# A change to a kernel

A Trainium2 kernel in raw Bass. Each change is traced through the code before it is run; then its result is given, and at the end why.

## The inputs

From the reference program:

~~~python
kernel_name = 'mk_seq_postln_d2_jaxref_r4_d88a14'
~~~

The reference program's inputs, by name, type and shape:

~~~text
L0_attn_x: float32 [4, 2048, 256]
L0_attn_Wq: float32 [256, 256]
L0_attn_bq: float32 [256]
L0_attn_Wk: float32 [256, 256]
L0_attn_bk: float32 [256]
L0_attn_Wv: float32 [256, 256]
L0_attn_bv: float32 [256]
L0_attn_Wo: float32 [256, 256]
L0_attn_bo: float32 [256]
L0_attn_orf: float32 [64, 16]
L0_ffn_w_gate: float32 [704, 256]
L0_ffn_w_up: float32 [704, 256]
L0_ffn_w_down: float32 [256, 704]
L1_attn_wq: float32 [256, 256]
L1_attn_wk_a: float32 [64, 256]
L1_attn_wk_b: float32 [256, 64]
L1_attn_wv_a: float32 [64, 256]
L1_attn_wv_b: float32 [256, 64]
L1_attn_wo: float32 [256, 256]
L1_ffn_w_router: float32 [256, 8]
L1_ffn_wi: float32 [8, 256, 1024]
L1_ffn_wo: float32 [8, 1024, 256]
~~~

## The kernel

This version passes the check below. Parts that the changes do not touch are left out, as marked.

~~~python
from collections import Counter
from contextlib import ExitStack
from itertools import chain
import numpy as np
import concourse.bass as bass
from concourse import mybir
F32 = mybir.dt.float32
BF16 = mybir.dt.bfloat16
I32 = mybir.dt.int32
U32 = mybir.dt.uint32
ALU = mybir.AluOpType
ACT = mybir.ActivationFunctionType
AX = mybir.AxisListType.X
P = 128
NT = 64
D = 256
CH = 16
EPS_LN = 1e-5
RAISE = 2.0 ** 22
LEAST = 1.5 * RAISE
SLOTS = 1280
BIG = 16385.0
CAP = 160
ORDER = "SSMMSSVB"
START = 20
# ... lines 26 to 42 stand in the diff
    stats = None
    for c in chunks:
# ... lines 45 to 51 stand in the diff
            yield [("num", C, ht)]
        yield []
        for g in range(2):
            yield [("o", C, g)] + ([("st0", C)] if g else [])
        stats = C
    yield []
# ... lines 58 to 68 stand in the diff
            yield [("pt", b, c, k)]
        yield ([("pl", *divmod(4 * b + c + 1, 4))] if b and 4 * b + c + 1 < 16 else []) + [("pa", b, c)]
        yield [("px", b, c)]
        for w in "qk":
            for ht in range(2):
                yield [("pp", b, c, w, ht)]
# ... lines 75 to 133 left out
def together(plan, *streams):
    streams = list(streams)
    while streams:
        for s in list(streams):
            units = next(s, None)
            if units is None:
                streams.remove(s)
            else:
                plan += units
def woven(plan, *streams):
    at = [0.0] * len(streams)
    while True:
        k = min(range(len(streams)), key=lambda n: at[n])
        at[k] += 1.0 / streams[k][1]
        units = next(streams[k][0], None)
        if units is not None:
            plan += units
        elif k == 0:
            return
def make_plan():
    plan, prepared, ready, rows, bg = [], set(), set(), set(), []
# ... lines 155 to 166 left out
    def maxima():
        pend, carry, age = [], [], 0
        for n in range(16):
            for qc in range(4):
                for i in range(4):
                    for q in range(4):
                        for h in range(2):
                            age += 1
                            if age in (4, 8) and pend:
                                carry.append(pend.pop(0))
                            yield carry + [("M", n, qc, i, q, h), ("MR", n, qc, i, q, h)]
                            carry = []
                    if qc == 3 and n < 15:
                        while groups[n + 1][0] not in prepared:
                            background()
                        carry.append(("fm", n + 1, i))
# ... lines 183 to 185 left out
        yield carry + pend
    mx = maxima()
    def maximum():
        units = next(mx, None)
        if units:
# ... lines 191 to 206 stand in the diff
        units = next(side, None)
        if units:
            plan.extend(units)
            prepared.update(u[1] for u in units if u[0] == "prepared")
            if 0 in prepared:
                plan.extend(("fm", 0, i) for i in range(4))
    side = prep_order(0)
    plan += [("qx", 0), ("xa", 0), ("qx", 1), ("xa", 1)]
    for T in range(-1, NT + 7):
        pair, last = T // 2 - 1, T - 4
        if T % 2 == 0:
            if 0 <= pair < NT // 2:
                plan.append(("qa", pair))
        elif 0 <= pair < NT // 2:
            plan.append(("qc", pair))
# ... lines 222 to 260 left out
    for step in range(1025):
# ... lines 262 to 302 left out
        for stages in (("oa",), ("ob", "oc"), ("od",), (), (), ("oe",), ("og",)):
# ... lines 304 to 330 left out
        self.eng, self.seen = eng, {}
    def wait_ge(self, sem, value):
        if self.seen.get(sem.name, 0) < value:
            self.eng.wait_ge(sem, value)
            self.seen[sem.name] = value
A_STAGES = ("S", "R1", "pt", "pa", "px", "pp", "pv")
D_STAGES = ("M", "fo", "r6", "r8", "im")
def program(nc, t, ctx):
    plan = make_plan()
    at, a_no, d_no = {}, {}, {}
    before = {s: {} for s in ("num", "o", "wt")}
    times = Counter()
    for step in plan:
        times[step[0]] += 1
        at[step] = times[step[0]]
# ... lines 346 to 349 left out
    def sb(name, shape, dt=F32):
# ... lines 351 to 353 left out
    def dram(name, shape, dt=F32):
        return nc.dram_tensor(name, shape, dt, kind="Internal").ap()
    ps = ctx.enter_context(nc.psum_tensor("ps", [P, 4096], F32))
    bank = lambda i, n=1: ps[:, 512 * i:512 * (i + n)]
    ident = sb("identity", [P, P])[:, :]
# ... lines 359 to 367 left out
    def take(name, shape, dt=F32):
# ... lines 369 to 377 left out
    flat = lambda v: v.rearrange("p a b -> p (a b)")
# ... lines 379 to 383 left out
    W, wxn, wc = (take(n, [P, 1536]) for n in ("W", "wxn", "wc"))
    wsc, wrs = (take(n, [P, 96]) for n in ("wsc", "wrs"))
    top[0] = mark0
    WT = {n: take(f"W{n}T", [P, 2, 256]) for n in "qkvo"}
    bqk = {n: take(f"b{n}", [P, 2]) for n in "qk"}
    bvo = {n: take(f"b{n}", [P, 256]) for n in "vo"}
    Wblk = take("Wblk", [P, 512])
    n8 = take("n8", [P, 8])
    nq = take("nq", [P, 2, 96])
# ... lines 393 to 396 left out
    xk = [take(f"xk{i}", [P, 2, 512]) for i in range(2)]
    xq_ = [take(f"xq_{i}", [P, 2, 512]) for i in range(2)]
    kT = [take(f"kT{i}", [P, 2, 512]) for i in range(2)]
    k2 = [take(f"k2{i}", [P, 2, 512]) for i in range(2)]
    qT = [take(f"qT{i}", [P, 2, 512]) for i in range(2)]
    q2 = take("q2", [P, 2, 512])
    va = [take(f"va{i}", [P, 4, 16, 32]) for i in range(2)]
    ns = [take(f"ns{i}", [P, 4, 16]) for i in range(2)]
    phi = [take(f"phi{i}", [P, 1024]) for i in range(3)]
# ... lines 406 to 540 left out
    eo = [dram(f"eo{g}", (SLOTS + 1, D)) for g in range(2)]
# ... lines 542 to 565 left out
    (ld_ident, ld_k, ld_v, ld_n, ld_orf, ld_q, ld_o, ld_selq, ld_w, ld_l1, ld_l2, ld_xc, ld_eb, ld_route, ld_rows, ld_at, ld_pk, ld_den) = (
        sem(n) for n in ("ld_ident", "ld_k", "ld_v", "ld_n", "ld_orf", "ld_q", "ld_o", "ld_selq", "ld_w", "ld_l1",
                         "ld_l2", "ld_xc", "ld_eb", "ld_route", "ld_rows", "ld_at", "ld_pk", "ld_den"))
    st_clear, st_x1, st_x2, st_parts, st_rd = (sem(n) for n in ("st_clear", "st_x1", "st_x2", "st_parts", "st_rd"))
    ld_x = [sem(f"ld_x{i}") for i in range(8)]
    ld_xk, ld_xq, ld_qk, st_er, ld_own, ld_gp = (
# ... lines 572 to 584 left out
    for step in plan:
        if step[0] in ("st0", "st1", "st2", "yp"):
            stats_at[step] = len(stats_at) + 1
        if step[0] in ("ap0", "ap2", "yn"):
            norm_at[step] = len(norm_at) + 1
        if step[0] in ("yw", "yp"):
            mix_at[step] = len(mix_at) + 1
    Q, QH = 5, 7
    def prepared(w, b):
# ... lines 594 to 599 stand in the diff
            return eng.matmul(out, a, b, start=start, stop=stop, skip_group_check=skip)
# ... lines 601 to 640 stand in the diff
                d = mm(bank(1 + ht), kT[C % 2][:, ht, j * P:(j + 1) * P], Wblk)
            d.then_inc(pe_phi, 1)
        def kv(n):
            C, j = divmod(n, 4)
            w.wait_ge(pool_phi, n + 1)
            w.wait_ge(dve_v, at["v", C, 1])
# ... lines 647 to 649 left out
            for G in range(4):
                for k in range(4):
                    h = 8 * (G // 2) + 2 * k + G % 2
                    d = mm(bank(3)[32 * k:32 * k + 32, 64 * G:64 * G + 64], va[C % 2][:, j, h, :], phi[n % 3][:, 64 * h:64 * h + 64],
                           first and G == 0, False, True)
            d.then_inc(pe_kv, 1)
        def kvt(b):
            w.wait_ge(act_kvs, b + 1)
            w.wait_ge(ld_ident, 16)
            w.wait_ge(act_kn, at["kn", 4 * b + 3])
            tr(bank(0)[:, 0:P], kvS[:, 0:P])
            tr(bank(0)[:, P:2 * P], kvS[:, P:2 * P]).then_inc(pe_kvt, 1)
        def wt(m, a):
            w.wait_ge(pool_wq, 4 * (m + 1))
            w.wait_ge(ld_ident, 16)
            w.wait_ge(act_wt, at["wt", m, a] - 1)
            w.wait_ge(dve_rec, before["num"]["wt", m, a])
            w.wait_ge(dve_o, before["o"]["wt", m, a])
            n = 64 if a == 5 else P
            for kt in range(2):
                if m == 2:
                    d = tr(bank(7)[0:n, kt * P:(kt + 1) * P], wxn[:, kt * 704 + a * P:kt * 704 + a * P + n])
                else:
                    d = tr(bank(7)[:, kt * P:kt * P + n], wxn[0:n, a * 256 + kt * P:a * 256 + (kt + 1) * P], n)
            d.then_inc(pe_wt, 1)
        def q(C, ht):
            i, b4 = C % 2, way_of(C)["banks"][0]
            w.wait_ge(ld_q, 32)
            w.wait_ge(ld_xq[i], 16 * (C // 2 + 1))
            if ht:
                w.wait_ge(act_q, at["q", C, 0])
            elif former(C) is not None:
# ... lines 682 to 687 stand in the diff
            b4 = way_of(C)["banks"][0]
            w.wait_ge(pool_q, at["q", C, 1])
            w.wait_ge(ld_n, 32)
            w.wait_ge(act_q, at["q", C, 1])
            mm(bank(b4)[0:96, :], nq[:, 0, :], way_of(C)["q2"][:, 0, :], True, False)
            mm(bank(b4)[0:96, :], nq[:, 1, :], way_of(C)["q2"][:, 1, :], False, True).then_inc(pe_nq, 1)
# ... lines 694 to 700 stand in the diff
                w.wait_ge(act_pq, at["pq", former(C), 1, 1])
            else:
                w.wait_ge(dve_phi, 64 if C else 0)
            for k in range(2):
                p = 2 * g + k
                mm(bank(b5 + k), Wblk[:, P * p:P * p + P], qT[i][:, ht, :], True, False)
            w.wait_ge(dve_nq, 3 * at["nq", C])
            w.wait_ge(pool_setup, 6)
            for k in range(2):
                d = mm(bank(b5 + k), selq[0:96, 4 * ht + 2 * g + k, :], way_of(C)["stk"][0:96, :], False, True)
            d.then_inc(pe_pq, 1)
        def num(C, ht):
# ... lines 713 to 715 left out
            w.wait_ge(pool_pq, at["pq", C, ht, 1])
            w.wait_ge(dve_kvt, C // 4 + 1)
            if ht:
                w.wait_ge(dve_rec, at["num", C, 0])
# ... lines 720 to 723 left out
            if b7 == 7:
                w.wait_ge(act_wt, before["wt"]["num", C, ht])
# ... lines 726 to 728 left out
            if ht:
                w.wait_ge(dve_at, at["num", C, 0])
            else:
                w.wait_ge(dve_nq, 3 * at["nq", C])
# ... lines 733 to 735 left out
        def o(C, g):
            b4, b5, b7 = way_of(C)["banks"]
            bb = (b7, b4)[g]
            w.wait_ge(dve_at, at["num", C, 1])
# ... lines 740 to 747 left out
        def phase1():
            w.wait_ge(dve_norm, CH)
# ... lines 750 to 812 left out
        def phase2():
# ... lines 814 to 859 left out
        def pv(b, c, j):
            w.wait_ge(act_A, a_of("pa", b, c))
            o = for_act("pv", b, c, j)
            mm(o[:, 0:256], lat[64:128, j * P:(j + 1) * P], wvb[64:128, :]).then_inc(pe_A, 1)
# ... lines 864 to 875 left out
        def S(n, st, i):
# ... lines 877 to 881 left out
            mm(o, KS[0:98, s, kt * P:(kt + 1) * P], QS[0:98, s, qc * 512:(qc + 1) * 512]).then_inc(pe_A, 1)
# ... lines 883 to 899 left out
        def r6(g):
# ... lines 901 to 903 left out
            mm(o, trib[:, P:2 * P], M.rearrange("p a b c -> p (a b c)")).then_inc(pe_D, 1)
        def r8(g):
            o = for_dve("r8", g)
            mm(o, trib[:, 0:P], M.rearrange("p a b c -> p (a b c)")).then_inc(pe_D, 1)
# ... lines 908 to 936 left out
        def ed(g, e):
# ... lines 938 to 940 left out
            for s in range(2):
                for f in range(8):
                    d = mm(bank(4)[0:80, 256 * s:256 * s + 256], h3[e % 2][:, f, 80 * s:80 * s + 80], wo[e][:, f, :], f == 0, f == 7)
            d.then_inc(pe_ed, 1)
        stages = {"k": k, "v": v, "kn": kn, "phi": phi_, "kv": kv, "kvt": kvt, "wt": wt, "q": q, "nq": nq_, "pq": pq, "num": num,
                  "o": o, "phase1": phase1, "tt": tt, "up": up, "dn": dn, "phase2": phase2, "pt": pt, "pa": pa, "px": px,
                  "pp": pp, "pv": pv, "M": M_, "R1": R1, "S": S, "V": V, "fo": fo,
                  "r6": r6, "r8": r8, "im": im, "phase3": phase3, "xt": xt, "eu": eu, "ed": ed}
        for step in plan:
            if step[0] in stages:
                stages[step[0]](*step[1:])
    def scalar_program(eng):
        w = Once(eng)
        def copy(out, a):
            return eng.activation(out, a, ACT.Copy, bias=0.0, scale=1.0)
        def k(C, ht):
            w.wait_ge(pe_k, at["k", C, ht])
# ... lines 958 to 969 stand in the diff
        def kvs(b):
            w.wait_ge(pe_kv, 16 * (b + 1))
            w.wait_ge(pe_kvt, b)
            copy(kvS, bank(3)[:, 0:256]).then_inc(act_kvs, 1)
        def magnitude(c, xn):
            return eng.activation(c, xn, ACT.Abs, bias=0.0, scale=RAISE)
        def wa(m):
            w.wait_ge(dve_wq, Q * (m + 1))
            w.wait_ge(pool_wq, 4 * m)
            magnitude(wc, wxn).then_inc(act_wq, 1)
# ... lines 980 to 994 left out
        def q(C, ht):
# ... lines 996 to 998 left out
            if C > 1:
                w.wait_ge(pe_num, at["num", C - 2, 1])
            eng.activation(qT[C % 2][:, ht, :], bank(b4), ACT.Identity, bias=bqk["q"][:, ht:ht + 1], scale=1.0).then_inc(act_q, 1)
        def nq_(C):
            b4 = way_of(C)["banks"][0]
            w.wait_ge(pe_nq, at["nq", C])
            if former(C) is not None:
                w.wait_ge(pe_num, at["num", former(C), 1])
            else:
                w.wait_ge(pe_kv, 64 if C else 0)
            copy(way_of(C)["stk"][0:96, :], bank(b4)[0:96, :]).then_inc(act_nq, 1)
        def pq(C, ht, g):
            b5 = way_of(C)["banks"][1]
            w.wait_ge(pe_pq, at["pq", C, ht, g])
            if former(C) is not None:
                w.wait_ge(pe_num, at["num", former(C), ht])
# ... lines 1015 to 1018 left out
            eng.activation(flat(way_of(C)["phq"][ht][:, 2 * g:2 * g + 2, :]), bank(b5, 2), ACT.Exp, bias=0.0, scale=1.0).then_inc(act_pq, 1)
        def phase1():
            w.wait_ge(pe_o, 32)
            w.wait_ge(dve_norm, CH)
            w.wait_ge(pe_fold, 1)
            copy(flat(wqR), bank(6)).then_inc(act_fold, 1)
            w.wait_ge(pe_fold, 2)
            copy(wkR[0:64, :], bank(6)[0:64, 0:256]).then_inc(act_fold, 1)
            w.wait_ge(pe_fold, 4)
            copy(wo1[:, :, 256:264], bank(6)[:, 0:16].rearrange("p (a b) -> p a b", a=2)).then_inc(act_fold, 1)
# ... lines 1029 to 1045 left out
        def up(T):
# ... lines 1047 to 1049 left out
            eng.activation(sg[T % 2].rearrange("p (a b) -> p a b", a=2), bank(0, 2).rearrange("p (a b) -> p a b", a=2)[:, :, 0:352],
                           ACT.Silu, bias=0.0, scale=1.0).then_inc(act_up, 1)
        def ap1(T0):
# ... lines 1053 to 1065 left out
        def pt(b, c, k):
# ... lines 1067 to 1069 left out
            copy(x2T[:, k, :], o).then_inc(act_A, 1)
        def pa(b, c):
# ... lines 1072 to 1074 left out
            copy(lat, o).then_inc(act_A, 1)
        def px(b, c):
            o = from_pe("px", b, c)
            T0 = 16 * b + 4 * c
            copy(L[:, T0:T0 + 4, :].rearrange("p a b -> p (a b)"), o[:, 0:32]).then_inc(act_A, 1)
        def pp(b, c, qk, ht):
            w.wait_ge(pool_ps, 4 * (at["ps", b, c, qk] - 1))
            o = from_pe("pp", b, c, qk, ht)
            copy(pres[:, ht, :], o).then_inc(act_A, 1)
        def pv(b, c, j):
# ... lines 1085 to 1088 left out
            copy(vst[i][:, :, 0:16], o[:, 0:256].rearrange("p (a b) -> p a b", a=16)).then_inc(act_A, 1)
        def R1(n, qc):
            w.wait_ge(ld_rows, 128 * (at["R1", n, qc] - 1))
            o = from_pe("R1", n, qc)
            copy(mres[0:16, :], o[0:16, 0:P]).then_inc(act_A, 1)
        def S(n, st, i):
# ... lines 1095 to 1098 left out
            eng.activation(Pb[(u - 1) % 9], o, ACT.Exp, bias=0.0, scale=0.25).then_inc(act_A, 1)
        def c1(n, qc):
# ... lines 1101 to 1103 left out
            copy(Ob, bank(3)).then_inc(act_Ob, 1)
        def r2(g):
            w.wait_ge(dve_r1, g + 1)
            eng.activation(pr, tmp, ACT.Exp, bias=0.0, scale=1.0).then_inc(act_r2, 1)
        def xt(g, b):
# ... lines 1109 to 1116 left out
            copy(xT[:, :, c:c + P], bank(0)[:, 0:256].rearrange("p (k t) -> p k t", k=2)).then_inc(act_xt, 1)
        def eu(g, e, n):
# ... lines 1119 to 1122 left out
            eng.activation(flat(h3[i][:, fs[0]:fs[1], :]), bank((1, 2, 3, 5)[(x - 1) % 4])[:, 0:160 * (fs[1] - fs[0])], ACT.Relu,
                           bias=0.0, scale=1.0).then_inc(act_eu, 1)
        def ed(g, e):
# ... lines 1126 to 1128 left out
            copy(flat(er[i][0:80]), bank(4)[0:80, :]).then_inc(act_ed, 1)
        stages = {"k": k, "kn": kn, "phi": phi_, "kvs": kvs, "wa": wa, "xa": xa, "ha": ha, "wt": wt, "q": q, "nq": nq_, "pq": pq,
# ... lines 1131 to 1133 left out
        for step in plan:
            if step[0] in stages:
                stages[step[0]](*step[1:])
    def vector_program(eng):
# ... lines 1138 to 1140 left out
        def quant(x, n, sc, rs, xn, own, made):
            eng.tensor_reduce(rs, blk(x), AX, ALU.max, apply_absolute_value=True).then_inc(own, 1)
            w.wait_ge(own, made + 1)
            eng.tensor_scalar(sc, rs, 1.0 / 6.0, 1e-12, ALU.mult, ALU.max).then_inc(own, 1)
            w.wait_ge(own, made + 2)
            eng.reciprocal(rs, sc).then_inc(own, 1)
            w.wait_ge(own, made + 3)
            eng.tensor_scalar(rs, rs, -(1.0 - 2.0 ** -24), None, ALU.mult).then_inc(own, 1)
            w.wait_ge(own, made + 4)
            eng.tensor_tensor(blk(xn), blk(x), wide(rs, n // 16, 16), ALU.mult).then_inc(own, 1)
        def norm_stats(x, step, tiles=4):
# ... lines 1152 to 1159 left out
            d.then_inc(dve_ag, 1)
        def norm_apply(x, of, tiles=4):
            i = (stats_at[of] - 1) % 8
            w.wait_ge(pool_rstd, stats_at[of])
            for j in range(tiles):
                d = eng.tensor_scalar(x[:, j, :], x[:, j, :], mv[:, i, j, 0:1], rstd[:, i, j:j + 1], ALU.subtract, ALU.mult)
# ... lines 1166 to 1177 stand in the diff
            quant(W, 1536, wsc, wrs, wxn, dve_wq, Q * m)
# ... lines 1179 to 1189 stand in the diff
            C, j = divmod(n, 4)
            w.wait_ge(pe_phi, n + 1)
            w.wait_ge(act_kn, C + 1)
            if n > 2:
                w.wait_ge(pe_kv, n - 2)
            eng.tensor_tensor(phi[n % 3].rearrange("p (a b) -> p a b", a=16), bank(1, 2).rearrange("p (a b) -> p a b", a=16),
                              wide(ns[C % 2][:, j, :], 16, 64), ALU.add).then_inc(dve_phi, 1)
        def kvt(b):
            w.wait_ge(pe_kvt, b + 1)
            w.wait_ge(pool_setup, 5)
            if b > 1:
                w.wait_ge(pe_num, at["num", 4 * b - 5, 1])
            V, Dn = kvV[b % 2], kvD[b % 2]
            kv = bank(0)[:, 0:256].rearrange("p (a b) -> p a b", a=8)
# ... lines 1204 to 1206 left out
            eng.tensor_copy(Dn[64:128, :, 16:32], kv[64:128, :, 16:32]).then_inc(dve_kvt, 1)
        def nq_(C):
            f, b4, x = way_of(C), way_of(C)["banks"][0], 3 * at["nq", C]
            stk, m2, sr = f["stk"], f["m2"], f["sr"]
            w.wait_ge(act_nq, at["nq", C])
            if C == 13:
                w.wait_ge(pe_kv, 64)
            eng.tensor_tensor(sr[0:96, :], bank(b4)[0:96, :], stk[0:96, :], ALU.subtract).then_inc(dve_nq, 1)
# ... lines 1215 to 1218 left out
            eng.tensor_tensor(stk[64:96, :], sr[64:96, :], m2[64:96, :], ALU.subtract).then_inc(dve_nq, 1)
        def num(C, ht):
# ... lines 1221 to 1229 left out
            eng.tensor_tensor(aT[C % 2][:, ht, :], bank(b4), f["rB"], ALU.mult).then_inc(dve_at, 1)
        def o(C, g):
# ... lines 1232 to 1235 left out
            eng.tensor_tensor(x, bank(bb).rearrange("p (a b) -> p a b", a=2), x, ALU.add).then_inc(dve_o, 1)
        def st0(C):
            w.wait_ge(dve_o, at["o", C, 1])
            norm_stats(X[:, 4 * C:4 * C + 4, :], ("st0", C))
        def ap0(C):
            norm_apply(X[:, 4 * C:4 * C + 4, :], ("st0", C))
        def phase1():
            w.wait_ge(pe_o, 32)
            w.wait_ge(dve_norm, CH)
# ... lines 1245 to 1248 left out
            eng.tensor_tensor(wrc, wr8, bank(7)[:, 0:8].unsqueeze(1).to_broadcast([P, 2, 8]), ALU.subtract).then_inc(dve_vst, 1)
        def qx(G):
            i = G % 2
            w.wait_ge(dve_norm, norm_at["ap0", G])
# ... lines 1253 to 1257 left out
        def up(T):
# ... lines 1259 to 1263 left out
            eng.tensor_tensor(hh[p % 2][:, 704 * b:704 * b + 704].rearrange("p (a b) -> p a b", a=2),
                              bank(2, 2).rearrange("p (a b) -> p a b", a=2)[:, :, 0:352],
                              sg[b].rearrange("p (a b) -> p a b", a=2), ALU.mult).then_inc(dve_up, 1)
# ... lines 1267 to 1273 left out
        def qb(p):
# ... lines 1275 to 1277 left out
            eng.scalar_tensor_tensor(out=hn[i], in0=hc, scalar=LEAST, in1=hn[i], op0=ALU.max, op1=ALU.add).then_inc(dve_qh, 1)
        def qc(p):
            i = p % 2
            w.wait_ge(dve_qh, QH * p + 6)
            eng.scalar_tensor_tensor(out=hn[i], in0=hc, scalar=LEAST, in1=hn[i], op0=ALU.max, op1=ALU.subtract).then_inc(dve_qh, 1)
            w.wait_ge(dve_qh, QH * p + 7)
            eng.tensor_tensor(blk(hn[i]), blk(hn[i]), wide(hs[i][0], 88, 16), ALU.mult).then_inc(dve_rh, 1)
        def da(T):
            w.wait_ge(pe_dn, T + 1)
            eng.tensor_tensor(X[:, T, :], bank(7)[:, 0:256], X[:, T, :], ALU.add).then_inc(dve_da, 1)
        def st1(T0):
# ... lines 1289 to 1317 left out
        def st2(T0):
# ... lines 1319 to 1326 left out
        made = [0]
# ... lines 1328 to 1343 left out
        def r3(g):
            w.wait_ge(act_r2, g + 1)
            chain(eng.tensor_reduce(m1, pr, AX, ALU.add))
            w.wait_ge(dve_route, made[0])
            chain(eng.reciprocal(m1, m1))
            w.wait_ge(dve_route, made[0])
            chain(eng.tensor_tensor(pr, pr, wide(m1, 32, 8), ALU.mult))
        def r4(g, k):
            best = gk[:, k, :]
            w.wait_ge(dve_route, made[0])
            chain(eng.tensor_reduce(best, pr, AX, ALU.max))
            w.wait_ge(dve_route, made[0])
            chain(eng.tensor_tensor(tmp, pr, wide(best, 32, 8), ALU.is_equal))
            w.wait_ge(dve_route, made[0])
            chain(eng.scalar_tensor_tensor(out=tmp, in0=tmp, scalar=-8.0, in1=iot0, op0=ALU.mult, op1=ALU.add))
        def r5(g, k):
            w.wait_ge(dve_route, made[0])
            chain(eng.tensor_reduce(m1, tmp, AX, ALU.min))
            w.wait_ge(dve_route, made[0])
            chain(eng.tensor_tensor(mk[:, k, :, :], tmp, wide(m1, 32, 8), ALU.is_equal))
            w.wait_ge(dve_route, made[0])
# ... lines 1365 to 1370 left out
        def r7(g):
            w.wait_ge(dve_D, d_of("r6", g))
            chain(eng.tensor_tensor_scan(out=inc, data0=seg, data1=tot, initial=0.0, op0=ALU.mult, op1=ALU.add))
            w.wait_ge(dve_route, made[0])
            chain(eng.tensor_tensor(inc, inc, tot, ALU.subtract))
        def r8(g):
            o = from_pe("r8", g)
            w.wait_ge(dve_route, made[0])
            eng.tensor_tensor(pos, o, inc, ALU.add).then_inc(dve_D, 1)
        def r9(g, k):
            if k == 0:
                w.wait_ge(dve_D, d_of("r8", g))
                chain(eng.tensor_scalar(inc, pos, float(CAP), 1e5, ALU.is_ge, ALU.mult))
                w.wait_ge(dve_route, made[0])
                chain(eng.tensor_tensor(pos, pos, inc, ALU.add))
            w.wait_ge(dve_route, made[0])
            chain(eng.tensor_tensor(tmp, pos.rearrange("p (a k c) -> p a k c", a=8, k=2)[:, :, k, :].rearrange("p e t -> p t e"), iot1, ALU.add))
            w.wait_ge(dve_route, made[0])
            chain(eng.tensor_tensor(tmp, tmp, mk[:, k, :, :], ALU.mult))
            w.wait_ge(dve_route, made[0])
            chain(eng.tensor_reduce(slotf[:, k, :], tmp, AX, ALU.add))
        def r10(g):
            w.wait_ge(dve_route, made[0])
# ... lines 1394 to 1402 left out
            w.wait_ge(dve_route, made[0])
# ... lines 1404 to 1407 left out
            w.wait_ge(dve_route, made[0])
            chain(eng.scalar_tensor_tensor(out=pm, in0=pm, scalar=-128.0, in1=sf, op0=ALU.mult, op1=ALU.add))
        def iv(g, j):
            w.wait_ge(dve_route, made[0])
# ... lines 1412 to 1415 left out
            eng.tensor_tensor(mvt[j % 2], Bk[:, ks, :].unsqueeze(2).to_broadcast([P, 8, 5, 10]),
                              K5.rearrange("p k t c -> p (k t) c")[:, ks, :].unsqueeze(3).to_broadcast([P, 8, 5, 10]), ALU.mult).then_inc(dve_iv, 1)
        def im(g, j):
            o = from_pe("im", g, j)[:, 0:50].rearrange("p (a b) -> p a b", a=5)
            if j:
                w.wait_ge(dve_D, d_of("im", g, j - 1))
                eng.tensor_tensor(acc, o, acc, ALU.add).then_inc(dve_D, 1)
            else:
                eng.tensor_copy(acc, o).then_inc(dve_D, 1)
        def it(g):
# ... lines 1426 to 1429 left out
            w.wait_ge(dve_route, made[0])
            chain(eng.scalar_tensor_tensor(out=tf[:, 1:3, :], in0=acc[:, 1:3, :], scalar=-1.0, in1=tz, op0=ALU.add, op1=ALU.add))
            w.wait_ge(dve_route, made[0])
            chain(eng.tensor_scalar(tf[:, 2, :], tf[:, 2, :], float(SLOTS), None, ALU.min))
            w.wait_ge(dve_route, made[0])
            eng.tensor_copy(tabs[g], tf).then_inc(dve_slots, 1)
        def yw(g, f):
# ... lines 1437 to 1440 left out
            for j in range(5):
                d = eng.scalar_tensor_tensor(out=z[:, j, :], in0=y[:, j, :], scalar=gt[g][:, 0, 5 * f + j:5 * f + j + 1], in1=z[:, j, :],
                                             op0=ALU.mult, op1=ALU.add)
            d.then_inc(dve_mix, 1)
        def yp(g, f):
# ... lines 1446 to 1448 left out
            for j in range(5):
                d = eng.scalar_tensor_tensor(out=z[:, j, :], in0=y[:, j, :], scalar=gt[g][:, 1, 5 * f + j:5 * f + j + 1], in1=z[:, j, :],
                                             op0=ALU.mult, op1=ALU.add)
            d.then_inc(dve_mix, 1)
            w.wait_ge(dve_mix, mix_at["yp", g, f])
# ... lines 1454 to 1460 stand in the diff
                  "yn": yn}
        for step in plan:
            if step[0] in stages:
                stages[step[0]](*step[1:])
    def pool_program(eng):
        w = Once(eng)
        def setup():
# ... lines 1468 to 1471 left out
            eng.tensor_copy(flat(selq[0:96]), flat(phq[0][0:96, 0:2, :])).then_inc(pool_setup, 1)
        def res(C):
            x = X[:, 4 * C:4 * C + 4, :]
            w.wait_ge(ld_x[C % 8], 16 * (C // 8 + 1))
            w.wait_ge(ld_o, 32)
            eng.tensor_tensor(x, x, bvo["o"].unsqueeze(1).to_broadcast([P, 4, D]), ALU.add).then_inc(pool_res, 1)
        def k(C, ht):
            w.wait_ge(act_k, at["k", C, ht])
            w.wait_ge(pe_kn, C - 1 if C > 1 else 0)
            x = kT[C % 2][:, ht, :]
            eng.tensor_tensor(k2[C % 2][:, ht, :], x, x, ALU.mult).then_inc(pool_k2, 1)
        def phi_(n):
            w.wait_ge(act_phi, n + 1)
            eng.tensor_scalar(phi[n % 3], phi[n % 3], 1e-6, 0.125, ALU.add, ALU.mult).then_inc(pool_phi, 1)
        def rounded(x, c, sc, own, made):
            eng.tensor_scalar(c, c, LEAST, None, ALU.max).then_inc(own, 1)
            w.wait_ge(own, made + 1)
            eng.tensor_tensor(x, x, c, ALU.add).then_inc(own, 1)
            w.wait_ge(own, made + 2)
            eng.tensor_tensor(x, c, x, ALU.subtract).then_inc(own, 1)
# ... lines 1492 to 1500 stand in the diff
                w.wait_ge(pe_nq, at["nq", former(C)])
            else:
                w.wait_ge(pe_kn, 16 if C else 0)
            x = qT[C % 2][:, ht, :]
            eng.tensor_tensor(way_of(C)["q2"][:, ht, :], x, x, ALU.mult).then_inc(pool_q, 1)
        def pq(C, ht, g):
            x = way_of(C)["phq"][ht][:, 2 * g:2 * g + 2, :]
            w.wait_ge(act_pq, at["pq", C, ht, g])
            eng.tensor_scalar(x, x, 1e-6, 0.125, ALU.add, ALU.mult).then_inc(pool_pq, 1)
        def stats(*step):
# ... lines 1511 to 1515 left out
            eng.tensor_scalar(vpe[:, i, 0:k], mv[:, i, 0:k, 1], EPS_LN, None, ALU.add).then_inc(pool_eps, 1)
            w.wait_ge(pool_eps, n)
            eng.tensor_tensor(rstd[:, i, 0:k], vpe[:, i, 0:k], nhalf[:, 0:k], ALU.pow).then_inc(pool_rstd, 1)
        def oe(n, qc):
            w.wait_ge(act_Ob, at["c1", n, qc])
            w.wait_ge(ld_den, 16 * at["oe", n, qc])
            eng.tensor_tensor(den, Ob, den, ALU.mult).then_inc(pool_at, 1)
        def st0(C):
            stats("st0", C)
        def st1(T0):
            i = (stats_at["st1", T0] - 1) % 8
            stats("st1", T0)
            eng.tensor_scalar(shift[:, i, :], mv[:, i, 0:4, 0], -1.0, None, ALU.mult).then_inc(pool_eps1, 1)
            w.wait_ge(pool_eps1, T0 // 4 + 1)
            w.wait_ge(pool_rstd, stats_at["st1", T0])
            eng.tensor_tensor(shift[:, i, :], shift[:, i, :], rstd[:, i, 0:4], ALU.mult).then_inc(pool_shift, 1)
        def st2(T0):
# ... lines 1533 to 1535 left out
        def of(T0):
            i, x = (stats_at["st2", T0] - 1) % 8, 5 * (at["of", T0] - 1)
            c = shift[:, i, :]
            w.wait_ge(pool_rstd, stats_at["st2", T0])
            eng.tensor_tensor(c, mv[:, i, 0:4, 1], rstd[:, i, 0:4], ALU.mult).then_inc(pool_of, 1)
            w.wait_ge(pool_of, x + 1)
            eng.tensor_tensor(c, c, rstd[:, i, 0:4], ALU.mult).then_inc(pool_of, 1)
            w.wait_ge(pool_of, x + 2)
            eng.tensor_scalar(c, c, EPS_LN, None, ALU.add).then_inc(pool_of, 1)
# ... lines 1545 to 1551 left out
        def phase1():
            w.wait_ge(pe_o, 32)
            w.wait_ge(dve_norm, CH)
# ... lines 1555 to 1557 left out
        def phase2():
# ... lines 1559 to 1562 left out
        def ps(b, c, qk):
# ... lines 1564 to 1568 left out
            eng.tensor_tensor(pres, pres, parts[:, 0, :, :], ALU.subtract).then_inc(pool_ps, 1)
# ... lines 1570 to 1572 left out
            eng.tensor_tensor(parts[:, 2, :, :], pres, parts[:, 1, :, :], ALU.subtract).then_inc(pool_ps, 1)
        def R2(n, qc):
# ... lines 1575 to 1578 left out
            eng.tensor_tensor(mres[0:16, :], mres[0:16, :], mrow[0:16, 0, :], ALU.subtract).then_inc(pool_R2, 1)
# ... lines 1580 to 1591 left out
        def gp(g, f):
            for k in range(2):
                w.wait_ge(st_er[k], 64 * (g + 1))
            w.wait_ge(st_clear, 32)
# ... lines 1596 to 1598 left out
            elif f:
# ... lines 1600 to 1603 left out
            for j in range(5):
                eng.indirect_dma_start(
                    out=y[:, j, :], out_offset=None, in_=eo[g][:, :],
                    in_offset=bass.IndirectOffsetOnAxis(ap=tabs[g][:, 2, 5 * f + j:5 * f + j + 1], axis=0),
                    bounds_check=SLOTS, oob_is_err=False).then_inc(ld_gp[f], 16)
        def ys(g, f):
            w.wait_ge(dve_norm, norm_at["yn", g, f])
            w.wait_ge(st_of, 16 * 8 * (g + 1))
            for b in range(5 * f, 5 * f + 5):
# ... lines 1613 to 1619 stand in the diff
            if step[0] in stages:
                stages[step[0]](*step[1:])
    def sync_program(eng):
        w = Once(eng)
        load = eng.dma_start
        rows = lambda d, T0: d[P * T0:P * T0 + 512, :].rearrange("(a p) d -> p a d", p=P)
# ... lines 1626 to 1643 stand in the diff
            load(bvo["o"], t["bo"]).then_inc(ld_o, 16)
# ... lines 1645 to 1651 stand in the diff
        def w0():
            w.wait_ge(dve_setup, 5)
            for g in range(2):
                load(eo[g][SLOTS:SLOTS + 1, :], W[0:1, 0:256]).then_inc(st_clear, 16)
        def wl(m):
            if m == 0:
                w.wait_ge(st_clear, 32)
            w.wait_ge(pool_wq, 4 * m)
            if m == 2:
                load(W[:, 0:1408].rearrange("p (a b) -> p a b", a=2), t["wd"].rearrange("(a p) b -> p a b", p=P)).then_inc(ld_w, 16)
            else:
                x = t[("wg", "wu")[m]]
                load(W[:, 0:1280].rearrange("p (a b) -> p a b", a=5), x[0:640, :].rearrange("(a p) b -> p a b", p=P)).then_inc(ld_w, 16)
                load(W[0:64, 1280:1536], x[640:704, :]).then_inc(ld_w, 16)
        def v(C, g):
            if g and C + 2 < CH:
                w.wait_ge(pe_v, at["v", C, 1])
                fetch(C + 2, xk[C % 2], ld_xk[C % 2])
        def fq(C):
            if C + 2 < CH:
                w.wait_ge(pe_q, at["q", C, 1])
                fetch(C + 2, xq_[C % 2], ld_xq[C % 2])
        def phase1():
            w.wait_ge(pe_o, 32)
            w.wait_ge(dve_norm, CH)
            load(eb[:, 0, :], t["rot"]).then_inc(ld_l1, 16)
            load(flat(wq1), t["wq1"]).then_inc(ld_l1, 16)
            load(eb[:, 3, 0:128], t["wkb"]).then_inc(ld_l1, 16)
            load(flat(wo1d), t["wo1"]).then_inc(ld_l1, 16)
            load(flat(wkaT), t["wkvaT"]).then_inc(ld_l2, 16)
            load(wvb[64:128, :], t["wvbT"]).then_inc(ld_l2, 16)
            load(wo1[:, :, 0:256], t["wo1T"].rearrange("p (a b) -> p a b", a=2)).then_inc(ld_l2, 16)
            load(flat(wr8), t["wr"]).then_inc(ld_l2, 16)
        def ap1(T0):
            w.wait_ge(act_norm, T0 // 4 + 1)
            load(rows(x1d, T0), X[:, T0:T0 + 4, :]).then_inc(st_x1, 16)
        def phase2():
# ... lines 1689 to 1741 left out
        def od(n, qc):
# ... lines 1743 to 1745 left out
            load(den, rd.unsqueeze(1).to_broadcast([4, 32, 512])).then_inc(ld_den, 16)
# ... lines 1747 to 1775 left out
        def we(e):
# ... lines 1777 to 1787 left out
            load(flat(wi[e]), t["wi"][e, :, :]).then_inc(ld_we[e], 16)
            load(flat(wo[e]), t["wo2"][e, :, :]).then_inc(ld_we[e], 16)
        def ed(g, e):
            i = e % 2
            w.wait_ge(act_ed, at["ed", g, e])
            load(eo[g][CAP * e:CAP * e + CAP, :].rearrange("(a p) d -> p a d", p=80), er[i][0:80]).then_inc(st_er[i], 16)
        def yo(g, f):
            for k in range(2):
                w.wait_ge(st_er[k], 16 * (4 * g + 2 * f + 2))
            if g:
                w.wait_ge(pe_ed, 8 + 2)
            elif f:
                w.wait_ge(dve_mix, mix_at["yw", g, 0])
            else:
# ... lines 1802 to 1808 stand in the diff
            if step[0] in stages:
                stages[step[0]](*step[1:])
        w.wait_ge(st_of, 16 * 16)
        w.wait_ge(st_fin, 16 * 20)
    block = ctx.enter_context(nc.Block())
# ... lines 1814 to 1821 left out
def layout(inputs):
# ... lines 1823 to 1845 left out
    n8, nq, sq = np.zeros((P, 8), np.float32), np.zeros((P, 2, 96), np.float32), np.zeros((96, 8, 2, 64), np.float32)
# ... lines 1847 to 1893 left out
~~~

## The check

Each version is built for the chip and then run in the instruction-level simulator with its race detector on. The run must end, and the outputs must be finite and agree with the reference within bounds. A version can fail by a data race, a semaphore race, a deadlock, NaN or inf, wrong values, a read of memory that it has not written, or a refusal by the build. The simulator fills memory that was never written with NaN and refuses most reads of bytes that still belong to an earlier tile.

## Change 1, to the kernel above

~~~diff
--- before.py
+++ after.py
@@ -26,17 +26,21 @@
 LEAD = 10
 FETCH = 14
 OUT = {0: ("oa",), 5: ("ob", "oc"), 7: ("od",), 10: ("oe",), 12: ("og",)}
-KRATE = 40
-WRATE = 34
+KRATE = 46
+WRATE = 45
 def keys_order(b):
+    made = lambda C: [("k", C, 0), ("k", C, 1), ("v", C, 0), ("v", C, 1), ("kn", C)]
+    for step in made(4 * b):
+        yield [step]
     for C in range(4 * b, 4 * b + 4):
-        for ht in range(2):
-            yield [("k", C, ht)]
-        for g in range(2):
-            yield [("v", C, g)]
+        ahead = made(C + 1) if C % 4 < 3 else []
         for j in range(4):
             n = 4 * C + j
-            yield [("kn", C)] * (j == 0) + [("phi", n)] + [("kv", n - 1)] * (n % 16 > 0)
+            yield [("phi", n)] + [("kv", n - 1)] * (n % 16 > 0)
+            if ahead:
+                yield ahead[j:j + 1] if j < 3 else ahead[3:]
+        if b == 0:
+            yield [("rl", 2 * C), ("rl", 2 * C + 1)]
     yield [("kv", 16 * b + 15), ("kvs", b)]
     yield [("kvt", b)]
 def queries_order(b, chunks, way):
@@ -45,7 +49,7 @@
         C = 4 * b + c
         for ht in range(2):
             yield [("q", C, ht)]
-        yield [("fq", C)] + ([("ap0", stats)] if stats is not None else []) + [("nq", C)]
+        yield [("fq", C)] + ([("ap0", stats)] if stats is not None else []) + [("nq", C), ("res", C)]
         for ht in range(2):
             for g in range(2):
                 yield [("pq", C, ht, g)]
@@ -58,11 +62,18 @@
     yield [("ap0", C)]
 def weights_order():
     for m in range(3):
-        yield ([("w0",)] if m == 0 else []) + [("wl", m)]
+        yield [("wl", m)]
+        yield from [[]] * 4
         yield [("wq", m)]
+        yield from [[]] * 2
         yield [("wa", m)]
+        for i in range(4):
+            yield []
+            yield [("wb", m, i)]
+        yield from [[]] * 2
         for a in range(6):
             yield [("wt", m, a)]
+            yield []
 def prep_order(b):
     for c in range(4):
         for k in range(2):
@@ -191,16 +202,16 @@
             plan.extend(units)
             rows.update(u[1:] for u in units if u[0] == "R2")
     plan.append(("setup",))
-    plan.extend(("res", C) for C in range(8))
     w = weights_order()
-    woven(plan, (keys_order(0), 34), (w, WRATE))
+    together(plan, keys_order(0))
+    plan.append(("w0",))
     for b in range(3):
         k = keys_order(b + 1)
         woven(plan, (queries_order(b, range(4), 0), 49), (k, KRATE), (w, WRATE))
         together(plan, k)
-        if b == 0:
+        if b == 1:
             together(plan, w)
-            plan.extend(("res", C) for C in range(8, CH))
+            plan.extend(("rl", C) for C in range(8, CH))
     together(plan, queries_order(3, (0, 2), 0), queries_order(3, (1, 3), 1))
     plan.append(("phase1",))
     def beside():
@@ -594,6 +605,8 @@
         w.wait_ge(st_parts, 96 * 8 * (b + 1))
         for i in range(3):
             w.wait_ge(st_vst[i], 16 * ((16 * b + 18 - i) // 3))
+    k_bank = lambda C, ht: bank(4 if C < 4 and ht else 0)
+    v_bank = lambda C, g: bank(5 + g if C < 4 else 0)
     def tensor_program(eng):
         w = Once(eng)
         def mm(out, a, b, start=True, stop=True, skip=False):
@@ -601,40 +614,49 @@
         def tr(out, a, n=P):
             return eng.transpose(out, a, ident[0:n, 0:n])
         def k(C, ht):
-            i = C % 2
+            i, o = C % 2, k_bank(C, ht)
             w.wait_ge(ld_k, 32)
             w.wait_ge(ld_xk[i], 16 * (C // 2 + 1))
-            if ht:
+            if C < 4:
+                if ht and C:
+                    w.wait_ge(act_kn, at["kn", C - 1])
+                elif C:
+                    w.wait_ge(act_k, at["k", C - 1, 0])
+            elif ht:
                 w.wait_ge(act_k, at["k", C, 0])
             elif C % 4:
                 w.wait_ge(act_kn, at["kn", C - 1])
-            elif C:
+            else:
                 w.wait_ge(dve_kvt, C // 4)
-            mm(bank(0), WT["k"][:, 0, ht * P:(ht + 1) * P], xk[i][:, 0, :], True, False)
-            mm(bank(0), WT["k"][:, 1, ht * P:(ht + 1) * P], xk[i][:, 1, :], False, True).then_inc(pe_k, 1)
+            mm(o, WT["k"][:, 0, ht * P:(ht + 1) * P], xk[i][:, 0, :], True, False)
+            mm(o, WT["k"][:, 1, ht * P:(ht + 1) * P], xk[i][:, 1, :], False, True).then_inc(pe_k, 1)
         def v(C, g):
             i = C % 2
             w.wait_ge(ld_v, 32)
-            if g:
+            if C < 4:
+                if C:
+                    w.wait_ge(dve_v, at["v", C - 1, g])
+            elif g:
                 w.wait_ge(dve_v, at["v", C, 0])
             else:
                 w.wait_ge(act_k, at["k", C, 1])
             for j in (0, 1):
                 for k in range(2):
-                    d = mm(bank(0)[:, 256 * j:256 * j + 256], xk[i][:, k, (2 * g + j) * P:(2 * g + j + 1) * P], WT["v"][:, k, :], k == 0, k == 1)
+                    d = mm(v_bank(C, g)[:, 256 * j:256 * j + 256], xk[i][:, k, (2 * g + j) * P:(2 * g + j + 1) * P], WT["v"][:, k, :], k == 0, k == 1)
             d.then_inc(pe_v, 1)
         def kn(C):
             w.wait_ge(pool_k2, at["k", C, 1])
             w.wait_ge(ld_n, 32)
-            w.wait_ge(dve_v, at["v", C, 1])
+            if C >= 4:
+                w.wait_ge(dve_v, at["v", C, 1])
             for j in range(4):
                 for ht in range(2):
-                    d = mm(bank(0)[:, 16 * j + 8 * ht:16 * j + 8 * ht + 8], k2[C % 2][:, ht, j * P:(j + 1) * P], n8)
+                    d = mm(k_bank(C, 1)[:, 16 * j + 8 * ht:16 * j + 8 * ht + 8], k2[C % 2][:, ht, j * P:(j + 1) * P], n8)
             d.then_inc(pe_kn, 1)
         def phi_(n):
             C, j = divmod(n, 4)
             w.wait_ge(act_k, at["k", C, 1])
-            w.wait_ge(dve_setup, 2)
+            w.wait_ge(dve_setup, 4)
             if n:
                 w.wait_ge(dve_phi, n)
             for ht in range(2):
@@ -682,6 +704,8 @@
                 w.wait_ge(dve_o, at["o", former(C), 1])
             elif C:
                 w.wait_ge(dve_kvt, 4)
+            else:
+                w.wait_ge(act_kn, 4)
             mm(bank(b4), WT["q"][:, 0, ht * P:(ht + 1) * P], xq_[i][:, 0, :], True, False)
             mm(bank(b4), WT["q"][:, 1, ht * P:(ht + 1) * P], xq_[i][:, 1, :], False, True).then_inc(pe_q, 1)
         def nq_(C):
@@ -694,7 +718,9 @@
         def pq(C, ht, g):
             i, (b4, b5, b7) = C % 2, way_of(C)["banks"]
             w.wait_ge(act_q, at["q", C, 1])
-            w.wait_ge(dve_setup, 2)
+            w.wait_ge(dve_setup, 4)
+            if C == 0:
+                w.wait_ge(dve_v, at["v", 3, 1])
             if ht or g:
                 w.wait_ge(act_pq, at["pq", C, (2 * ht + g - 1) // 2, (g + 1) % 2])
             elif former(C) is not None:
@@ -958,12 +984,12 @@
             w.wait_ge(ld_k, 32)
             if C > 1:
                 w.wait_ge(pe_phi, 4 * (C - 1))
-            eng.activation(kT[C % 2][:, ht, :], bank(0), ACT.Identity, bias=bqk["k"][:, ht:ht + 1], scale=1.0).then_inc(act_k, 1)
+            eng.activation(kT[C % 2][:, ht, :], k_bank(C, ht), ACT.Identity, bias=bqk["k"][:, ht:ht + 1], scale=1.0).then_inc(act_k, 1)
         def kn(C):
             w.wait_ge(pe_kn, C + 1)
             if C > 1:
                 w.wait_ge(dve_phi, 4 * (C - 1))
-            copy(flat(ns[C % 2]), bank(0)[:, 0:64]).then_inc(act_kn, 1)
+            copy(flat(ns[C % 2]), k_bank(C, 1)[:, 0:64]).then_inc(act_kn, 1)
         def phi_(n):
             w.wait_ge(dve_phi, n + 1)
             eng.activation(phi[n % 3], phi[n % 3], ACT.Exp, bias=0.0, scale=1.0).then_inc(act_phi, 1)
@@ -1166,12 +1192,11 @@
             d.then_inc(dve_norm, 1)
         def setup():
             eng.memset(Wblk, 0.0).then_inc(dve_setup, 1)
+            for v in va:
+                eng.memset(v, 1.0).then_inc(dve_setup, 1)
             w.wait_ge(ld_orf, 128)
             eng.tensor_scalar(Wblk, Wblk, 0.5, None, ALU.mult).then_inc(dve_setup, 1)
-            for v in va:
-                eng.memset(v, 1.0).then_inc(dve_setup, 1)
-        def w0():
-            eng.memset(W, 0.0).then_inc(dve_setup, 1)
+            eng.memset(W[0:1, 0:256], 0.0).then_inc(dve_setup, 1)
         def wq(m):
             w.wait_ge(ld_w, (32, 64, 80)[m])
             w.wait_ge(pe_wt, 6 * m)
@@ -1179,11 +1204,11 @@
         def v(C, g):
             w.wait_ge(pe_v, at["v", C, g])
             w.wait_ge(ld_v, 32)
-            w.wait_ge(dve_setup, 4)
+            w.wait_ge(dve_setup, 3)
             if C > 1:
                 w.wait_ge(pe_kv, 4 * (C - 1))
             for j in (0, 1):
-                d = eng.tensor_tensor(va[C % 2][:, 2 * g + j, :, 0:16], bank(0)[:, 256 * j:256 * j + 256].rearrange("p (a b) -> p a b", a=16),
+                d = eng.tensor_tensor(va[C % 2][:, 2 * g + j, :, 0:16], v_bank(C, g)[:, 256 * j:256 * j + 256].rearrange("p (a b) -> p a b", a=16),
                                       bvo["v"].rearrange("p (a b) -> p a b", a=16), ALU.add)
             d.then_inc(dve_v, 1)
         def phi_(n):
@@ -1454,7 +1479,7 @@
             norm_stats(z, ("yp", g, f), 5)
         def yn(g, f):
             norm_apply(xr[g][:, 5 * f:5 * f + 5, :], ("yp", g, f), 5)
-        stages = {"setup": setup, "w0": w0, "wq": wq, "v": v, "phi": phi_, "kvt": kvt, "nq": nq_, "num": num, "o": o, "st0": st0,
+        stages = {"setup": setup, "wq": wq, "v": v, "phi": phi_, "kvt": kvt, "nq": nq_, "num": num, "o": o, "st0": st0,
                   "ap0": ap0, "phase1": phase1, "qx": qx, "up": up, "qa": qa, "qb": qb, "qc": qc, "da": da, "st1": st1,
                   "phase2b": phase2b, "MR": MR, "mx": mx, "ob": ob, "fo": fo, "st2": st2, "ap2": ap2, "r0": r0, "r1": r1,
                   "r3": r3, "r4": r4, "r5": r5, "r6": r6, "r7": r7, "r8": r8, "r9": r9, "r10": r10, "iv": iv, "im": im, "it": it, "yw": yw, "yp": yp,
@@ -1492,9 +1517,20 @@
             w.wait_ge(own, made + 3)
             x = x.rearrange("p (b k) -> p b k", k=16)
             eng.tensor_tensor(x, x, sc.unsqueeze(2).to_broadcast(list(x.shape)), ALU.mult).then_inc(own, 1)
-        def wa(m):
+        def wb(m, i):
+            x = 4 * m + i
             w.wait_ge(act_wq, m + 1)
-            rounded(wxn, wc, wsc, pool_wq, 4 * m)
+            w.wait_ge(pool_wq, x)
+            if i == 0:
+                d = eng.tensor_scalar(wc, wc, LEAST, None, ALU.max)
+            elif i == 1:
+                d = eng.tensor_tensor(wxn, wxn, wc, ALU.add)
+            elif i == 2:
+                d = eng.tensor_tensor(wxn, wc, wxn, ALU.subtract)
+            else:
+                v = wxn.rearrange("p (b k) -> p b k", k=16)
+                d = eng.tensor_tensor(v, v, wsc.unsqueeze(2).to_broadcast(list(v.shape)), ALU.mult)
+            d.then_inc(pool_wq, 1)
         def q(C, ht):
             w.wait_ge(act_q, at["q", C, ht])
             if former(C) is not None:
@@ -1613,7 +1649,7 @@
                 eng.indirect_dma_start(
                     out=t["out"][:, :], out_offset=bass.IndirectOffsetOnAxis(ap=tabs[g][:, 1, b:b + 1], axis=0),
                     in_=xr[g][:, b, :], in_offset=None, bounds_check=8191, oob_is_err=False).then_inc(st_fin, 16)
-        stages = {"setup": setup, "res": res, "k": k, "phi": phi_, "wa": wa, "q": q, "pq": pq, "st0": st0, "st1": st1, "st2": st2,
+        stages = {"setup": setup, "res": res, "k": k, "phi": phi_, "wb": wb, "q": q, "pq": pq, "st0": st0, "st1": st1, "st2": st2,
                   "yp": yp, "of": of, "phase1": phase1, "xa": xa, "phase2": phase2, "ps": ps, "oe": oe, "R2": R2, "gx": gx,
                   "gp": gp, "ys": ys}
         for step in plan:
@@ -1626,18 +1662,18 @@
         def fetch(C, buf, s):
             load(flat(buf), t["xT"][C, :, :]).then_inc(s, 16)
         def setup():
-            load(ident, t["ident"]).then_inc(ld_ident, 16)
+            load(bqk["k"], t["bk"]).then_inc(ld_k, 16)
             load(flat(WT["k"]), t["WkT"]).then_inc(ld_k, 16)
             fetch(0, xk[0], ld_xk[0])
-            fetch(1, xk[1], ld_xk[1])
-            load(bqk["k"], t["bk"]).then_inc(ld_k, 16)
             load(flat(WT["v"]), t["WvT"]).then_inc(ld_v, 16)
             load(bvo["v"], t["bv"]).then_inc(ld_v, 16)
-            load(n8, t["n8"]).then_inc(ld_n, 16)
-            load(flat(nq), t["nq"]).then_inc(ld_n, 16)
             w.wait_ge(dve_setup, 1)
             for h in range(8):
                 load(Wblk[16 * h:16 * h + 16, 64 * h:64 * h + 64], t["orfT"]).then_inc(ld_orf, 16)
+            load(n8, t["n8"]).then_inc(ld_n, 16)
+            load(flat(nq), t["nq"]).then_inc(ld_n, 16)
+            fetch(1, xk[1], ld_xk[1])
+            load(ident, t["ident"]).then_inc(ld_ident, 16)
             load(flat(WT["q"]), t["WqT"]).then_inc(ld_q, 16)
             load(flat(WT["o"]), t["WoT"]).then_inc(ld_o, 16)
             load(bqk["q"], t["bq"]).then_inc(ld_q, 16)
@@ -1645,7 +1681,7 @@
             load(flat(phq[0][0:96, 0:2, :]), t["selq"]).then_inc(ld_selq, 16)
             fetch(0, xq_[0], ld_xq[0])
             fetch(1, xq_[1], ld_xq[1])
-        def res(C):
+        def rl(C):
             if C == 8:
                 w.wait_ge(pe_wt, 18)
             load(X[:, 4 * C:4 * C + 4, :], rows(t["x"], 4 * C)).then_inc(ld_x[C % 8], 16)
@@ -1802,7 +1838,7 @@
                 w.wait_ge(st_of, 256)
                 w.wait_ge(pe_D, d_of("fo", 63))
             load(half(yown, g, f), eo[g][640 * f:640 * f + 640, :].rearrange("(a p) d -> p a d", p=P)).then_inc(ld_own[f], 16)
-        stages = {"setup": setup, "res": res, "w0": w0, "wl": wl, "v": v, "fq": fq, "phase1": phase1, "ap1": ap1, "phase2": phase2,
+        stages = {"setup": setup, "rl": rl, "w0": w0, "wl": wl, "v": v, "fq": fq, "phase1": phase1, "ap1": ap1, "phase2": phase2,
                   "pl": pl, "ps": ps, "pv": pv, "fm": fm, "R2": R2, "fetch": fetch_group, "oa": oa, "oc": oc, "od": od, "og": og, "fl": fl, "ap2": ap2, "r0": r0, "of": of,
                   "we": we, "ed": ed, "yo": yo}
         for step in plan:
~~~

### Trace

1. The hunks in order.
 - Rates: `KRATE` becomes 46 and `WRATE` 45. `keys_order` makes chunk C+1 ahead and adds `rl`.
 - `queries_order` gains `("res", C)` beside `nq`.
 - `weights_order` spreads its steps and replaces part of `wa` by four `wb`.
 - `make_plan`: `keys_order(0)` runs alone, then `w0`; weights end after b = 1, then `rl` 8 to 15.
 - PE: `k_bank` and `v_bank` send chunks 0 to 3 to banks 0, 4, 5 and 6. Waits change in `k`, `v`, `kn`, `phi_`, `q` and `pq`.
 - ACT: `k` and `kn` read the new banks.
 - DVE: `setup` is reordered, and the clear of W shrinks from `eng.memset(W, 0.0)` to `eng.memset(W[0:1, 0:256], 0.0)`. `v` waits `dve_setup` 3.
 - Pool: `wb` takes the four rounding steps one at a time.
 - Sync: loads are reordered and `res` is renamed `rl`.

2. The key pipeline for b = 0. The first units are k(0,0), k(0,1), v(0,0), v(0,1), kn(0). Then come phi(0), k(1,0), phi(1)+kv(0), k(1,1), phi(2)+kv(1), v(1,0), phi(3)+kv(2), and v(1,1) with kn(1).
 Bank 0 holds k(C,0), and the next writer waits `act_k` of k(C-1,0). Bank 4 holds k(C,1), then kn(C).
 kn(C) waits `pool_k2`, which itself follows `act_k` of k(C,1). k(C+1,1) waits `act_kn` of C. Banks 5 and 6 are guarded by `dve_v` of the preceding chunk and the same g. For C = 3 no `ahead` remains. These bank reuses are ordered.

3. Does the handover out of the new banks lose a reader? q(0) writes bank `b4` after `act_kn` 4, so all four kn reads are done. pq(0) adds `w.wait_ge(dve_v, at["v", 3, 1])` before using its pair.
 kvt(0) writes bank 0 after `act_kn` of chunk 3; ACT has read k(3,0) before that. k(4,0) waits `dve_kvt` 1. The bank numbers inside `way_of` are left out, but those waits cover all of banks 4, 5 and 6.

4. Do buffer waits still refer to earlier plan units? v(2,0) comes at C = 1, j = 2 and DVE waits `pe_kv` 4; kv(5) is already planned, so the value is reachable. ACT k(2,0) comes after phi(4), with `pe_phi` 4 needed. kn(2) needs `dve_phi` 4. xk[0] is refetched only after `pe_v` of v(0,1), which follows both k(0) matmuls in PE order. No cycle appears.

5. `dve_setup` counts: Wblk memset gives 1, the two va memsets 2 and 3, the scale 4, the W clear 5. `v` needs 3, `phi_` and `pq` need 4, `w0` needs 5. Sync writes the ORF blocks after 1 and DVE scales after `ld_orf` 128. All five meanings agree.

6. `rl` 8 to 15 raise `ld_x[C % 8]` a second time. Could such an increment meet the wait of res(0) to res(7) for 16? `rl(8)` waits `pe_wt` 18.
 The weights have 31 units per m: 1+4+1+2+1+8+2+12, or 93 in all, with wt(2,5) as unit 92. A query stream has 4·12+2 = 50 units.
 In each `woven`, w is called while (n-1)/45 < 50/49, so 46 times; unit 92 falls at position 45/45 = 1.0 of b = 1. o(7,1) is query unit 48, at 47/49, hence earlier.
 wt(2,5) has `w.wait_ge(dve_o, before["o"]["wt", m, a])`, by its name the count of 16 o units. The head of DVE `o`, lines 1232 to 1235, is left out, so its link to `pool_res` cannot be quoted. With that link the second round is ordered behind all eight res waits; nothing printed shows a fault.

7. `res` order on Pool is C = 0 to 11, then 12, 13, 14, 15 through `together`, so a cumulative count stays valid. `rl(0)` to `rl(7)` precede query b = 0. Those data have a writer before their reader.

8. `wb` values: x = 4m+i, waits `pool_wq` x, then increments once, which gives 4m+4 at the end. wt(m) needs 4(m+1), wl(m) and wa(m) need 4m. Before the first `wb`, `act_wq` m+1 follows `dve_wq` 5(m+1). The operations match the old `rounded`. Interleaving other Pool work leaves wxn, wc and wsc alone.

9. The shrunken clear. Who writes the rest of W before `wq` reads it? For m = 0 the loads are `load(W[:, 0:1280]...)` and `load(W[0:64, 1280:1536], x[640:704, :])`. The first covers all 128 partitions of columns 0 to 1279. The second covers partitions 0 to 63 of columns 1280 to 1535.
 Partitions 64 to 127 of columns 1280 to 1535 get nothing: 64 · 256 floats. The new memset covers partition 0, columns 0 to 255 only.

10. Does the reader stay clear of that corner? `wq(m)` calls `quant(W, 1536, wsc, wrs, wxn, dve_wq, Q * m)`, whose first instruction is `eng.tensor_reduce(rs, blk(x), AX, ALU.max, apply_absolute_value=True)` with x = W whole, no partition slice. Its last one multiplies `blk(x)` again over W. So the corner is read at m = 0, by instruction 1 of `quant`. The old `eng.memset(W, 0.0)` had supplied zeros there.

11. Could an earlier tenant of the same bytes have written them? The arena lines 379 to 383 are left out. W is taken and then `top[0] = mark0`, and `rl(8)` waits `pe_wt` 18, which suggests that W shares space with X chunks 8 and up. Those are loaded only after the weights. The setup clear of W waits on no earlier tenant either. No printed line writes the corner before the first `wq`.

12. Does the garbage reach the output? For m = 0 and 1, a = 5 transposes `wxn[0:n, ...]` with n = 64, and m = 2 uses columns below 2·704 = 1408. The 16-wide blocks keep row and column ranges apart. So the final output need not carry the NaN. The fault is the read itself, at partitions 64 to 127.
 At m = 2 the load covers columns 0 to 1407, so columns 1408 to 1535 of those partitions are unwritten again.

13. Ranking. The bank moves, counts and the second `ld_x` round show no fault in the printed lines. The unwritten corner of W is read on every schedule, at the first `wq`, during query block 0. The forecast is a failure as a read of memory never written; the nearest neighbour is the same event reported as NaN on the way, since the filler is NaN. A pass would need the simulator to tolerate NaN that is discarded later.

Verdict before the run: it reads memory that it has not written, or goes out of bounds (chance of passing: 8 in 100).

### Result

The version read memory that it had not written, or went out of bounds.

~~~text
RuntimeError: Attempt to read data for sbuf tensor W (id: 22) accessed memory that's partially uninitialized
~~~

## Why change 1 failed

Another version passed the same check. Against the failing version:

~~~diff
--- before.py
+++ after.py
@@ -1196,7 +1196,7 @@
                 eng.memset(v, 1.0).then_inc(dve_setup, 1)
             w.wait_ge(ld_orf, 128)
             eng.tensor_scalar(Wblk, Wblk, 0.5, None, ALU.mult).then_inc(dve_setup, 1)
-            eng.memset(W[0:1, 0:256], 0.0).then_inc(dve_setup, 1)
+            eng.memset(W[:, 1280:1536], 0.0).then_inc(dve_setup, 1)
         def wq(m):
             w.wait_ge(ld_w, (32, 64, 80)[m])
             w.wait_ge(pe_wt, 6 * m)
@@ -1688,7 +1688,7 @@
         def w0():
             w.wait_ge(dve_setup, 5)
             for g in range(2):
-                load(eo[g][SLOTS:SLOTS + 1, :], W[0:1, 0:256]).then_inc(st_clear, 16)
+                load(eo[g][SLOTS:SLOTS + 1, :], W[0:1, 1280:1536]).then_inc(st_clear, 16)
         def wl(m):
             if m == 0:
                 w.wait_ge(st_clear, 32)
~~~

The message reports W "partially uninitialized". `eng.memset(W, 0.0)` was replaced by `eng.memset(W[0:1, 0:256], 0.0)`, which clears one partition. For m = 0 the loads fill `W[:, 0:1280]` on all partitions and `W[0:64, 1280:1536]`. Partitions 64 to 127 of columns 1280 to 1535, 64 × 256 floats, have no printed writer before `wq(0)`. After `ld_w` reaches 32, `wq(0)` calls `quant(W, 1536, ...)`, whose first instruction, `tensor_reduce(rs, blk(x), ...)`, reads all of W. The message names only the tensor; this instruction is the likely reader, because the `w0` load reads just the cleared row.

The deciding rule comes from the check and the message: an instruction such as this `tensor_reduce` must not read unwritten bytes, even if the result is later discarded.

The repair clears `W[:, 1280:1536]`, so the loads and the clear together cover W. That cures the read. Moving the `w0` source to `W[0:1, 1280:1536]` keeps the row stored to `eo` zero, and `wl(0)` still waits `st_clear` 32 before overwriting it.

By the printed code a chip would lose nothing: `wt` transposes `wxn[0:n, ...]` with n = 64 at a = 5, and for m = 2 only columns below 1408, all loaded. Garbage stays in unused elements (not run on a chip).

The trace in hindsight. Steps 9 and 10 decided it: the loads and the one-partition clear leave 64 · 256 floats of W unwritten, and `quant` reads W whole. The counts of 31 units per matrix, 93 in all, 46 calls per `woven`, and `dve_setup` 4 and 5 recount the same. Step 3 rested on left-out bank choices in `way_of`, step 6 on the unseen head of DVE `o`, and step 11 on unseen arena lines; the message settles step 11, since nothing had written the corner. The passing version keeps the bank moves and the `rl` order, so those doubts close for the simulator only. Step 12 rightly confined the garbage to elements that no transpose uses.

To carry over. When a full-buffer clear is narrowed, subtract the region of every load that lands before the first whole-buffer reader from the region that reader touches; where that reader is an instruction such as this `tensor_reduce`, any remainder must still be written or kept out of that read, even if its results are discarded.
